# A change to a kernel

A Trainium2 kernel in raw Bass. Each change is traced through the code before it is run; then its result is given, and at the end why.

## The kernel

This version passes the check below. Parts that the changes do not touch are left out, as marked.

~~~python
from contextlib import ExitStack
import concourse.bass as bass
from concourse import mybir
F32 = mybir.dt.float32
BF16 = mybir.dt.bfloat16
ALU = mybir.AluOpType
ACT = mybir.ActivationFunctionType
AX = mybir.AxisListType
P = 128
SEQ = 512
NT = SEQ // P
HD = 8
NH = 16
SLOT = 64
SPLIT = 6
BIG = -1.0e30
SCALE = float(HD) ** -0.5
LN_EPS = 1e-5
OFF_DIAG = {0: (512, 384), 2: (896, 128), 1: (1024, 256)}
HEAD_COLS = 1280
def ds(start, size):
    return bass.ds(start, size)
def tile_of(T, b, t):
    return T[:, ds(NT * b + t, 1), :].rearrange("p a d -> p (a d)")
def grouped_attention(nc, C, XT, H, NB):
    VD = 8
    KV = 4
    KR = 6 * HD
    RING = 5
    BUF = 3
# ... lines 31 to 37 stand in the diff
            return ctx.enter_context(nc.sbuf_tensor("ga_" + name, shape, dt))
        def sem(name):
            own.append(nc.alloc_semaphore(name="ga_" + name))
            return own[-1]
        wq = sb("wq", [P, 2, P])
        wk = sb("wk", [P, 2 * KV * HD])
        wv = sb("wv", [P, KV * HD])
        wout = sb("wout", [P, P])
        lnw = sb("lnw", [P, 1])
        rope = sb("rope", [P, 2, SEQ])
        k_rope = sb("k_rope", [2 * KV * HD, SEQ])
        pair_sum = sb("pair_sum", [2 * KV * HD, KV * HD])
        stats = sb("stats", [P, NT, 6])
        mv = sb("mv", [P, NT, 2])
        rstd = sb("rstd", [P, 4, NT])
        xn = sb("xn", [P, NT, P])
        xnT = sb("xnT", [P, SEQ])
        rotA = sb("rotA", [P, SEQ])
        rotB = sb("rotB", [P, SEQ])
        rotK = sb("rotK", [2 * KV * HD, SEQ])
        restK = sb("restK", [KV * HD, SEQ])
        partsQ = sb("partsQ", [P, 3, SEQ], BF16)
        partsK = sb("partsK", [KV * HD, 3, SEQ], BF16)
        qT = sb("qT", [P, BUF, 8, SEQ], BF16)
        kT = sb("kT", [P, BUF, KV, SEQ], BF16)
        V = sb("V", [P, BUF, NT, KV, 32])
        PT = sb("PT", [P, RING, 2, HEAD_COLS])
        bm = sb("bm", [P, NH, 9])
        mx = sb("mx", [P, NT, NH])
        mp = sb("mp", [P, NT, 2, 3, 8], BF16)
        mT = sb("mT", [48, SEQ], BF16)
        oT = sb("oT", [P, SEQ])
        rsum = sb("rsum", [P, 4 * NT])
        y = sb("y", [P, NT, P])
        yT = sb("yT", [P, SEQ])
# ... lines 73 to 80 stand in the diff
        w_loaded = sem("w_loaded")
        w_scaled = sem("w_scaled")
        ones_ready = sem("ones_ready")
        zeroed = sem("zeroed")
        stats_ready = sem("stats_ready")
        xn_ready = sem("xn_ready")
        h_ready = sem("h_ready")
        xT_filled = sem("xT_filled")
        xT_copied = sem("xT_copied")
        q_filled = sem("q_filled")
        qs_filled = sem("qs_filled")
        kk_filled = sem("kk_filled")
        k_summed = sem("k_summed")
        v_filled = sem("v_filled")
        v_taken = sem("v_taken")
        cos_done = sem("cos_done")
        sin_done = sem("sin_done")
        kk_done = sem("kk_done")
        k_taken = sem("k_taken")
        rotated = sem("rotated")
        q_two = sem("q_two")
        k_two = sem("k_two")
        q_split = sem("q_split")
        k_split = sem("k_split")
        q_stored = sem("q_stored")
        k_stored = sem("k_stored")
        m_stored = sem("m_stored")
        q_loaded = sem("q_loaded")
        k_loaded = sem("k_loaded")
        m_loaded = sem("m_loaded")
        max_filled = sem("max_filled")
        max_taken = sem("max_taken")
        shift_ready = sem("shift_ready")
        m_turned = sem("m_turned")
        mT_copied = sem("mT_copied")
        scored = sem("scored")
        probs = sem("probs")
        av_ready = sem("av_ready")
        o_copied = sem("o_copied")
        o_turned = sem("o_turned")
        o_used = sem("o_used")
        y_ready = sem("y_ready")
        yT_filled = sem("yT_filled")
        yT_copied = sem("yT_copied")
        proj_filled = sem("proj_filled")
        sum_done = sem("sum_done")
# ... lines 127 to 132 stand in the diff
                if taken[0] is not None:
                    pe.wait_ge(*taken[0])
            def turn_x(c):
                bank_free()
                pe.wait_ge(xn_ready, c + 1)
                for t in range(NT):
                    last = pe.transpose(M[:, t * P:(t + 1) * P], xn[:, t, :], C["ident"][:, :])
                last.then_inc(xT_filled, 1)
                taken[0] = (xT_copied, c + 1)
            def project_q(c):
                bank_free()
                pe.matmul(M[:, :], wq[:, 0, :], xnT[:, :], start=True, stop=True
                          ).then_inc(q_filled, 1)
                taken[0] = (cos_done, c + 1)
            def project_qs(c):
                bank_free()
                pe.matmul(M[:, :], wq[:, 1, :], xnT[:, :], start=True, stop=True
                          ).then_inc(qs_filled, 1)
                taken[0] = (sin_done, c + 1)
            def project_kk(c):
                bank_free()
                pe.matmul(M[0:2 * KV * HD, :], wk[:, :], xnT[:, :], start=True, stop=True
                          ).then_inc(kk_filled, 1)
                taken[0] = (kk_done, c + 1)
            def sum_k(c):
                bank_free()
                pe.matmul(M[0:KV * HD, :], pair_sum[:, :], rotK[:, :], start=True, stop=True
                          ).then_inc(k_summed, 1)
                taken[0] = (k_taken, c + 1)
            def project_v(c):
                bank_free()
                for t in range(NT):
                    last = pe.matmul(M[:, t * 32:(t + 1) * 32], xnT[:, t * P:(t + 1) * P], wv[:, :],
                                     start=(t == 0), stop=(t == NT - 1), skip_group_check=True)
                last.then_inc(v_filled, 1)
                taken[0] = (v_taken, c + 1)
            def turn_max(c):
                bank_free()
                pe.wait_ge(shift_ready, c + 1)
                for t in range(NT):
                    last = pe.transpose(Mb[0:48, t * P:(t + 1) * P],
                                        mp[:, t, :, :, :].rearrange("p i j h -> p (i j h)"),
                                        C["identb"][:, :])
                last.then_inc(m_turned, 1)
                taken[0] = (mT_copied, c + 1)
            def turn_o(b, g):
                bank_free()
                pe.wait_ge(o_copied, 4 * b + g + 1)
                for t in range(NT):
                    last = pe.transpose(M[:, t * P:(t + 1) * P], oT[:, t * P:(t + 1) * P],
                                        C["ident"][:, :])
                last.then_inc(o_turned, 1)
                taken[0] = (o_used, 4 * b + g + 1)
            def turn_y(p):
                bank_free()
                pe.wait_ge(y_ready, p + 1)
                for t in range(NT):
                    last = pe.transpose(M[:, t * P:(t + 1) * P], y[:, t, :],
                                        C["ident"][:, :])
                last.then_inc(yT_filled, 1)
                taken[0] = (yT_copied, p + 1)
            def project_out(p):
                bank_free()
                for t in range(NT):
                    last = pe.matmul(M[:, t * P:(t + 1) * P], yT[:, t * P:(t + 1) * P], wout[:, :],
                                     start=(t == 0), stop=(t == NT - 1), skip_group_check=True)
                last.then_inc(proj_filled, 1)
                taken[0] = (sum_done, p + 1)
            def operands(n, i, rows):
                pair, buf = n % 8, (n // 8) % BUF
                r = slice(64 * i, 64 * i + rows)
                return qT[r, buf, pair, :], kT[r, buf, pair // 2, :]
            def score(n, part):
# ... lines 206 to 221 stand in the diff
                            o, cols = LATER[j]
                            o, q0 = o - 512 * part, SEQ - cols
                        last = pe.matmul(bank[:, o:o + cols], k[:, j * P:(j + 1) * P],
                                         q[:, q0:q0 + cols], start=(part > 0),
                                         stop=(part > 0 or j == 3), skip_group_check=True)
                last.then_inc(scored, 1)
            def max_scores(n, part):
                u = 3 * n + part
# ... lines 230 to 247 stand in the diff
            def weigh(n, rounds):
                for r in rounds:
                    j, off = r // 2, r % 2
                    for c in range(4):
                        o, cols = LATER[j] if off else (j * P, P)
                        q0 = SEQ - cols if off else j * P
                        last = pe.matmul(O[32 * c:32 * c + 32, q0:q0 + cols],
                                         V[:, (n // 4) % BUF, j, n % 4, :],
                                         PT[:, (2 * n + c // 2) % RING, c % 2, o:o + cols],
                                         start=(r == 1), stop=(r == 6), skip_group_check=True)
                return last
            pe.wait_ge(w_scaled, 1)
            pe.wait_ge(zeroed, 1)
            for b in range(-3, NB + 1):
# ... lines 262 to 268 stand in the diff
                    if attending:
                        score(n, 0)
                    if s == 0 and exists(c2):
                        sum_k(c2)
                    if s == 1 and exists(c2):
                        project_v(c2)
                    if s == 4 and exists(p):
                        turn_y(p)
                    if s == 5 and exists(p):
                        project_out(p)
                    if s == 6 and exists(c3):
                        project_q(c3)
                    if s == 7 and exists(c3):
                        project_qs(c3)
                    if scanning:
                        max_scores(m, 0)
                    if weighing and s % 2 == 0:
                        pe.wait_ge(probs, 6 * group + 6)
                        if group:
                            pe.wait_ge(o_copied, group)
                        weigh(group, EARLY[0])
                    if weighing and s % 2 == 1:
                        weigh(group, DIAG[0])
                    if attending:
                        score(n, 1)
                    if scanning:
                        max_scores(m, 1)
                    if s == 0 and exists(p):
                        turn_o(p, 2)
                    if s == 2 and exists(p):
                        turn_o(p, 3)
                    if s == 3 and exists(c):
                        turn_max(c)
                    if s == 4 and exists(b):
                        turn_o(b, 0)
                    if s == 5 and exists(c3):
                        turn_x(c3)
                    if s == 6 and exists(b):
                        turn_o(b, 1)
                    if s == 7 and exists(c3):
                        project_kk(c3)
                    if attending:
                        score(n, 2)
                    if scanning:
                        max_scores(m, 2)
                    if weighing and s % 2 == 0:
                        weigh(group, EARLY[1])
                    if weighing and s % 2 == 1:
                        weigh(group, DIAG[1]).then_inc(av_ready, 1)
        def act_program(act):
            def copy_xT(c):
                act.wait_ge(xT_filled, c + 1)
                if c:
                    act.wait_ge(v_filled, c)
                act.activation(xnT[:, :], M[:, :], ACT.Copy).then_inc(xT_copied, 1)
            def copy_v(c):
                act.wait_ge(v_filled, c + 1)
                if c >= BUF:
                    act.wait_ge(av_ready, 4 * (c - BUF + 1))
                act.activation(V[:, c % BUF, :, :, 0:VD].rearrange("p t h d -> p (t h) d"),
                               M[:, 0:P].rearrange("p (a d) -> p a d", d=VD), ACT.Copy
                               ).then_inc(v_taken, 1)
            def copy_max(c):
                act.wait_ge(m_turned, c + 1)
                if c:
                    act.wait_ge(m_stored, 16 * c)
                act.activation(mT[:, :], Mb[0:48, 0:SEQ], ACT.Copy).then_inc(mT_copied, 1)
            def copy_o(b, g):
                n = 4 * b + g
                act.wait_ge(av_ready, n + 1)
                if n:
                    act.wait_ge(o_turned, n)
                act.activation(oT[:, :], O[:, :], ACT.Copy).then_inc(o_copied, 1)
            def copy_yT(p):
                act.wait_ge(yT_filled, p + 1)
                act.activation(yT[:, :], M[:, :], ACT.Copy).then_inc(yT_copied, 1)
            def exponentials(n, part):
                u = 3 * n + part
                act.wait_ge(scored, u + 1)
                if part == 0 and n >= RING:
# ... lines 349 to 355 stand in the diff
            for b in range(-3, NB + 1):
                p, c, c2, c3 = b - 1, b + 1, b + 2, b + 3
                for s in range(8):
                    n = 8 * b + s + 1
                    attending = 0 <= n < 8 * NB
                    if s == 0 and exists(p):
                        copy_o(p, 2)
                    if s == 2 and exists(p):
                        copy_o(p, 3)
                    if s == 4 and exists(b):
                        copy_o(b, 0)
                    if s == 6 and exists(b):
                        copy_o(b, 1)
                    if attending:
                        exponentials(n, 0)
                    if s == 1 and exists(c2):
                        copy_v(c2)
                    if s == 4 and exists(p):
                        copy_yT(p)
                    if attending:
                        exponentials(n, 1)
                    if s == 3 and exists(c):
                        copy_max(c)
                    if s == 5 and exists(c3):
                        copy_xT(c3)
                    if attending:
                        exponentials(n, 2)
        def pool_program(pool):
            def scales(c):
                pool.wait_ge(stats_ready, c + 1)
                pool.tensor_tensor(rstd[:, 0, :], mv[:, :, 1], C["ln_eps"][:, :], ALU.add)
                pool.drain()
                pool.tensor_tensor(rstd[:, 0, :], rstd[:, 0, :], C["half"][:, 0:NT], ALU.pow)
                pool.drain()
                pool.tensor_tensor(rstd[:, 1, :], mv[:, :, 1], rstd[:, 0, :], ALU.mult)
                pool.drain()
                pool.tensor_tensor(rstd[:, 1, :], rstd[:, 1, :], rstd[:, 0, :], ALU.mult)
                pool.drain()
                pool.tensor_tensor(rstd[:, 1, :], rstd[:, 1, :], C["ln_eps"][:, :], ALU.add)
                pool.drain()
                pool.tensor_tensor(rstd[:, 1, :], rstd[:, 1, :], C["half"][:, 0:NT], ALU.pow)
                pool.drain()
                pool.tensor_tensor(rstd[:, 2, :], rstd[:, 1, :], rstd[:, 0, :], ALU.mult)
                pool.drain()
            def normalise(c):
                if c:
                    pool.wait_ge(xT_filled, c)
                for t in range(NT):
                    last = pool.tensor_scalar(xn[:, t, :], tile_of(XT, c, t), mv[:, t, 0:1],
                                              rstd[:, 2, t:t + 1], ALU.subtract, ALU.mult)
                last.then_inc(xn_ready, 1)
            def residual(c):
                for t in range(NT):
                    last = pool.tensor_scalar(tile_of(H, c, t), tile_of(XT, c, t), mv[:, t, 0:1],
                                              rstd[:, 0, t:t + 1], ALU.subtract, ALU.mult)
                last.then_inc(h_ready, 1)
            def rotate(c):
                pool.wait_ge(sin_done, c + 1)
                pool.tensor_tensor(rotA[:, :], rotA[:, :], rotB[:, :], ALU.add).then_inc(rotated, 1)
            def third_q(c):
                pool.wait_ge(q_two, c + 1)
                pool.tensor_tensor(partsQ[:, 2, :], rotB[:, :], partsQ[:, 1, :], ALU.subtract
                                   ).then_inc(q_split, 1)
            def third_k(c):
                pool.wait_ge(k_two, c + 1)
                pool.tensor_tensor(partsK[:, 2, :], restK[:, :], partsK[:, 1, :], ALU.subtract
                                   ).then_inc(k_split, 1)
            def clip(p):
                pool.wait_ge(sum_done, p + 1)
                h = H[:, 4 * p:4 * p + 4, :]
                pool.tensor_scalar(h, h, 100.0, -100.0, ALU.min, ALU.max).then_inc(clipped, 1)
            pool.memset(kT[32:64, :, :, :], 1.0)
            pool.drain()
            pool.memset(kT[96:128, :, :, :], 1.0).then_inc(ones_ready, 1)
            pool.drain()
            for b in range(-3, NB + 1):
                p, c2, c3 = b - 1, b + 2, b + 3
                for s in range(8):
                    if s == 0 and exists(c2):
                        rotate(c2)
                    if s == 0 and exists(c2):
                        third_k(c2)
                    if s == 1 and exists(c2):
                        third_q(c2)
                    if s == 3 and exists(c3):
                        scales(c3)
                        normalise(c3)
                    if s == 5 and exists(c3):
                        residual(c3)
                    if s == 6 and exists(p):
                        clip(p)
            pool.wait_ge(clipped, NB)
        def dve_program(v):
            def measure(c):
                if c:
                    v.wait_ge(h_ready, c)
                for t in range(NT):
                    v.bn_stats(stats[:, t, :], tile_of(XT, c, t))
                v.drain()
                for t in range(NT):
                    last = v.bn_aggr(mv[:, t, :], stats[:, t, :])
                last.then_inc(stats_ready, 1)
            def cosines(c):
                v.wait_ge(q_filled, c + 1)
                v.tensor_tensor(rotA[:, :], M[:, :], rope[:, 0, :], ALU.mult).then_inc(cos_done, 1)
            def sines(c):
                v.wait_ge(qs_filled, c + 1)
                if c:
                    v.wait_ge(q_split, c)
                v.tensor_tensor(rotB[:, :], M[:, :], rope[:, 1, :], ALU.mult).then_inc(sin_done, 1)
            def rotate_k(c):
                v.wait_ge(kk_filled, c + 1)
                v.tensor_tensor(rotK[:, :], M[0:2 * KV * HD, :], k_rope[:, :], ALU.mult
                                ).then_inc(kk_done, 1)
            def split_k(c):
                v.wait_ge(k_summed, c + 1)
                if c:
                    v.wait_ge(k_stored, 48 * c)
                v.tensor_copy(partsK[:, 0, :], M[0:KV * HD, :])
                v.drain()
                v.tensor_tensor(restK[:, :], M[0:KV * HD, :], partsK[:, 0, :], ALU.subtract
                                ).then_inc(k_taken, 1)
                v.drain()
                v.tensor_copy(partsK[:, 1, :], restK[:, :]).then_inc(k_two, 1)
            def split_q(c):
                v.wait_ge(rotated, c + 1)
                if c:
                    v.wait_ge(q_stored, 48 * c)
                v.tensor_copy(partsQ[:, 0, :], rotA[:, :])
                v.drain()
                v.tensor_tensor(rotB[:, :], rotA[:, :], partsQ[:, 0, :], ALU.subtract)
                v.drain()
                v.tensor_copy(partsQ[:, 1, :], rotB[:, :]).then_inc(q_two, 1)
            def take_max(n, part):
                u = 3 * n + part
# ... lines 491 to 501 stand in the diff
                v.tensor_tensor(mx[:, 3, :], bm[:, :, 3], bm[:, :, 4], ALU.max)
                v.tensor_scalar(mx[:, 0, :], bm[:, :, 0], -1.0, None, ALU.mult)
                v.scalar_tensor_tensor(out=mx[:, 1, :], in0=bm[:, :, 1], scalar=1.0,
                                       in1=bm[:, :, 7], op0=ALU.mult, op1=ALU.max)
                v.scalar_tensor_tensor(out=mx[:, 2, :], in0=bm[:, :, 2], scalar=1.0,
                                       in1=bm[:, :, 8], op0=ALU.mult, op1=ALU.max)
                v.drain()
                v.tensor_tensor(mx[:, 3, :], mx[:, 3, :], bm[:, :, 5], ALU.max)
                v.drain()
                v.tensor_tensor(mx[:, 3, :], mx[:, 3, :], bm[:, :, 6], ALU.max)
                v.drain()
                v.tensor_scalar(mx[:, 1:4, :], mx[:, 1:4, :], -1.0, None, ALU.mult)
                v.drain()
                if c:
                    v.wait_ge(m_turned, c)
                full = mx[:, :, :].rearrange("p t (h i) -> p t i h", i=2)
                for j in range(3):
                    last = v.tensor_copy(mp[:, :, :, j, :], full)
                    if j < 2:
                        v.drain()
                        v.tensor_tensor(full, full, mp[:, :, :, j, :], ALU.subtract)
                        v.drain()
                last.then_inc(shift_ready, 1)
            def combine(b, g):
                v.wait_ge(o_turned, 4 * b + g + 1)
                o = M[:, :].rearrange("p (a d) -> p a d", d=32)
                v.reciprocal(rsum[:, :], o[:, :, VD])
                v.drain()
                if g == 0 and b:
                    v.wait_ge(yT_filled, b)
                lanes = y[:, :, 4 * VD * g:4 * VD * (g + 1)].rearrange("p t (c d) -> p t c d", d=VD)
                shares = rsum[:, :].rearrange("p (t c) -> p t c", t=NT).unsqueeze(3)
                last = v.tensor_tensor(lanes, o[:, :, 0:VD].rearrange("p (t c) d -> p t c d", t=NT),
                                       shares.to_broadcast([P, NT, 4, VD]), ALU.mult)
                last.then_inc(o_used, 1)
                if g == 3:
                    v.wait_ge(o_used, 4 * b + 4)
                    v.sem_inc(y_ready, 1)
            def add_out(p):
                v.wait_ge(proj_filled, p + 1)
                v.wait_ge(h_ready, p + 1)
                h = H[:, 4 * p:4 * p + 4, :]
                v.tensor_tensor(h, M[:, :].rearrange("p (t d) -> p t d", t=NT), h, ALU.add
                                ).then_inc(sum_done, 1)
            v.memset(V[:, :, :, :, :], 0.0)
            v.drain()
            v.memset(V[:, :, :, :, VD:VD + 1], 1.0).then_inc(zeroed, 1)
            v.wait_ge(w_loaded, 16 * 8)
            v.tensor_scalar(wq[:, :, :], wq[:, :, :], lnw[:, 0:1], None, ALU.mult)
            v.tensor_scalar(wk[:, :], wk[:, :], lnw[:, 0:1], None, ALU.mult)
            v.tensor_scalar(wv[:, :], wv[:, :], lnw[:, 0:1], None, ALU.mult).then_inc(w_scaled, 1)
# ... lines 553 to 559 stand in the diff
                    if s == 0 and exists(c2):
                        split_k(c2)
                    if s == 5 and exists(p):
                        add_out(p)
                    if s == 6 and exists(c3):
                        cosines(c3)
                    if s == 7 and exists(c3):
                        sines(c3)
                    if scanning:
                        take_max(m, 1)
                    if s == 0 and exists(c2):
                        split_q(c2)
                    if scanning:
                        take_max(m, 2)
                    if s == 0 and exists(p):
                        combine(p, 2)
                    if s == 2 and exists(p):
                        combine(p, 3)
                    if s == 2 and exists(c):
                        shift(c)
                    if s == 2 and exists(c3):
                        measure(c3)
                    if s == 4 and exists(b):
                        combine(b, 0)
                    if s == 6 and exists(b):
                        combine(b, 1)
                    if s == 7 and exists(c3):
                        rotate_k(c3)
        def sp_program(sp):
            def store_q(c):
                sp.wait_ge(q_split, c + 1)
                if c >= 2:
                    sp.wait_ge(q_loaded, 32 * (c - 1))
                sp.dma_start(stq[c % 2, :, 0:3, :], partsQ[:, 0:1, :].to_broadcast([P, 3, SEQ])
                             ).then_inc(q_stored, 16)
                sp.dma_start(stq[c % 2, :, 3:5, :], partsQ[:, 1:2, :].to_broadcast([P, 2, SEQ])
                             ).then_inc(q_stored, 16)
                sp.dma_start(stq[c % 2, :, 5:6, :], partsQ[:, 2:3, :]).then_inc(q_stored, 16)
            def store_k(c):
                sp.wait_ge(k_split, c + 1)
                if c >= 2:
                    sp.wait_ge(k_loaded, 32 * (c - 1))
                sp.dma_start(stk[c % 2, :, 0:3, :], partsK[:, 0:3, :]).then_inc(k_stored, 16)
                sp.dma_start(stk[c % 2, :, 3:5, :], partsK[:, 0:2, :]).then_inc(k_stored, 16)
                sp.dma_start(stk[c % 2, :, 5:6, :], partsK[:, 0:1, :]).then_inc(k_stored, 16)
            def load_q(c):
                sp.wait_ge(q_stored, 48 * (c + 1))
                if c >= BUF:
                    sp.wait_ge(scored, 24 * (c - BUF + 1))
                for e in range(2):
                    sp.dma_start(qT[64 * e:64 * e + KR, c % BUF, :, :],
                                 stq[c % 2].rearrange("(p e d) s n -> e (d s) p n", e=2, d=HD)[e]
                                 ).then_inc(q_loaded, 16)
            def load_k(c):
                sp.wait_ge(k_stored, 48 * (c + 1))
                for e in range(2):
                    sp.dma_start(kT[64 * e:64 * e + KR, c % BUF, :, :],
                                 stk[c % 2].rearrange("(g d) s n -> (d s) g n", d=HD)
                                 ).then_inc(k_loaded, 16)
            def store_max(c):
                sp.wait_ge(mT_copied, c + 1)
                if c >= 2:
                    sp.wait_ge(m_loaded, 32 * (c - 1))
                sp.dma_start(stm[c % 2], mT[:, :]).then_inc(m_stored, 16)
            def load_max(c):
                sp.wait_ge(m_stored, 16 * (c + 1))
                for e in range(2):
                    sp.dma_start(qT[64 * e + KR:64 * e + KR + 3, c % BUF, :, :],
                                 stm[c % 2].rearrange("(e j p) n -> e j p n", e=2, j=3)[e]
                                 ).then_inc(m_loaded, 16)
            sp.dma_start(wq[:, :, :], C["g_wq_dram"]).then_inc(w_loaded, 16)
            sp.dma_start(wk[:, :], C["g_wk_dram"]).then_inc(w_loaded, 16)
            sp.dma_start(wv[:, :], C["g_wv_dram"]).then_inc(w_loaded, 16)
            sp.dma_start(lnw[:, :], C["ln1w_dram"]).then_inc(w_loaded, 16)
            sp.dma_start(rope[:, :, :], C["g_rope_dram"]).then_inc(w_loaded, 16)
            sp.dma_start(k_rope[:, :], C["k_rope_dram"]).then_inc(w_loaded, 16)
            sp.dma_start(pair_sum[:, :], C["pair_sum_dram"]).then_inc(w_loaded, 16)
            sp.dma_start(wout[:, :], C["g_wout_dram"]).then_inc(w_loaded, 16)
            sp.wait_ge(ones_ready, 1)
            for b in range(-3, NB):
# ... lines 640 to 656 left out
def diff_attention(nc, C, XT, NB):
# ... lines 658 to 666 left out
    with ExitStack() as ctx:
        def sb(name, shape, dt=F32):
            return ctx.enter_context(nc.sbuf_tensor("da_" + name, shape, dt))
# ... lines 670 to 699 left out
        SX = ctx.enter_context(nc.psum_tensor("da_SX", [P, 2, 512], F32))
        SY = ctx.enter_context(nc.psum_tensor("da_SY", [P, 3, 512], F32))
        O = ctx.enter_context(nc.psum_tensor("da_O", [P, 512], F32))
        M = ctx.enter_context(nc.psum_tensor("da_M", [P, 2, 512], F32))
# ... lines 704 to 746 left out
        def pe_program(pe):
            def turn_x(c):
# ... lines 749 to 751 left out
                elif c == 1:
# ... lines 753 to 765 left out
            def project_qs(c):
                if c >= 2:
                    pe.wait_ge(o_used, 4 * (c - 2) + 2)
                elif c == 1:
# ... lines 770 to 873 left out
            def weigh(n, rounds):
                for r in rounds:
                    j, off = r // 2, r % 2
                    for c in range(4):
                        if off:
                            o, cols = later(c % 2)[j]
                        else:
                            o, cols = j * P, P
                        q0 = SEQ - cols if off else j * P
                        last = pe.matmul(O[32 * c:32 * c + 32, q0:q0 + cols],
                                         V[:, (n // 4) % 2, j, 2 * (n % 4) + c % 2, :],
                                         PT[:, (2 * n + c // 2) % RING, c % 2, o:o + cols],
# ... lines 886 to 954 left out
        def act_program(act):
# ... lines 956 to 965 left out
            def rms(c, x):
# ... lines 967 to 969 left out
                act.activation(rs[:, x, :], M[:, 1, :], ACT.Ln, scale=1.0 / HD,
                               bias=C["rms_eps"][:, 0:1]).then_inc(ss_taken[x], 1)
                act.drain()
                act.activation(rs[:, x, :], rs[:, x, :], ACT.Exp, scale=-0.5).then_inc(rs_ready[x], 1)
# ... lines 974 to 984 left out
            def exp_diagonal(n):
# ... lines 986 to 988 left out
                act.activation(PT[:, n % RING, :, 0:512], SX[:, :, :], ACT.Exp, scale=SCALE
                               ).then_inc(probs_x, 1)
            def exp_later(n):
                act.wait_ge(y_scored, n + 1)
                act.activation(PT[:, n % RING, :, 512:HEAD_COLS],
                               SY[:, :, :].rearrange("p a n -> p (a n)").rearrange(
                                   "p (i n) -> p i n", i=2), ACT.Exp, scale=SCALE
# ... lines 996 to 998 left out
            act.activation(lam_s[:, 2:4], lam_s[:, 0:2], ACT.Exp).then_inc(lam_exps, 1)
# ... lines 1000 to 1075 left out
        def dve_program(v):
# ... lines 1077 to 1157 left out
            v.tensor_reduce(lam_s[:, 0:2], lam[:, 0:4:2, :], AX.X, ALU.add).then_inc(lam_sums, 1)
# ... lines 1159 to 1270 left out
def expert_stage(nc, C, XT, H, NB):
    E, F = 8, 256
    FC = F // P
    with ExitStack() as ctx:
        def sb(name, shape, dt=F32):
            return ctx.enter_context(nc.sbuf_tensor("moe_" + name, shape, dt))
        def ps(name, shape, dt=F32):
            return ctx.enter_context(nc.psum_tensor("moe_" + name, shape, dt))
        def sem(name):
            return C["sems"].enter_context(nc.semaphore("moe_" + name))
# ... lines 1281 to 1321 left out
        def pe_program(pe):
# ... lines 1323 to 1334 left out
            def down(b, e, first):
                pe.wait_ge(a_ready, FC * (E * b + e) + FC)
                if not (first and e < 2):
# ... lines 1338 to 1346 left out
            def step(b, par, first, last_b):
                for e in range(E):
                    for f in range(FC):
                        if not (first and e == 0):
                            pe.wait_ge(a_ready, FC * (E * b + e) + f - 1)
                        elif f == 0:
# ... lines 1353 to 1357 left out
                    if e:
                        down(b, e - 1, first)
# ... lines 1360 to 1364 left out
                down(b, E - 1, first)
# ... lines 1366 to 1369 left out
        def act_program(act):
            def exps(c):
                act.wait_ge(top_ready, c + 1)
                act.activation(ex[:, :, :], ex[:, :, :], ACT.Exp).then_inc(ex_ready, 1)
# ... lines 1374 to 1376 left out
            def step(b, par, first, last_b):
                for e in range(E):
                    for f in range(FC):
                        n = FC * (E * b + e) + f
                        act.wait_ge(gu_filled, n + 1)
                        if not (first and e == 0):
# ... lines 1383 to 1392 left out
        def pool_program(pool):
# ... lines 1394 to 1403 left out
            def step(b, par, first, last_b):
# ... lines 1405 to 1408 left out
        def dve_program(v):
# ... lines 1410 to 1436 left out
            def weights(c, par):
# ... lines 1438 to 1448 left out
                v.tensor_reduce(esum[:, :], pick[:, :, :], AX.X, ALU.add)
# ... lines 1450 to 1465 left out
            def step(b, par, first, last_b):
                for e in range(E):
                    for f in range(FC):
                        n = FC * (E * b + e) + f
                        v.wait_ge(silu_ready, n + 1)
                        if not (first and e < 2):
# ... lines 1472 to 1509 left out
def ternary_weights(nc, C, ctx):
    def sb(name, shape):
        return ctx.enter_context(nc.sbuf_tensor("ff_" + name, shape, F32))
    W = {"wfc": sb("wfc", [P, 4, P]), "wpr": sb("wpr", [P, 512]), "uT": sb("uT", [16, 512]),
         "fbT": sb("fbT", [16, 16]), "vv": sb("vv", [16, P]), "gate": sb("gate", [P, 1])}
    return W, C["sems"].enter_context(nc.semaphore("ff_w_loaded"))
# ... lines 1516 to 1522 left out
def ternary_stage(nc, C, XT, XC, W, w_loaded, NB):
# ... lines 1524 to 1529 left out
    with ExitStack() as ctx:
        def sb(name, shape, dt=F32):
            return ctx.enter_context(nc.sbuf_tensor("ff_" + name, shape, dt))
        def ps(name, shape, dt=F32):
            return ctx.enter_context(nc.psum_tensor("ff_" + name, shape, dt))
        def sem(name):
            return C["sems"].enter_context(nc.semaphore("ff_" + name))
# ... lines 1537 to 1643 left out
        def act_program(act):
# ... lines 1645 to 1658 left out
            for b in range(NB):
                for k in range(KC):
# ... lines 1661 to 1663 left out
                    elif b:
# ... lines 1665 to 1687 left out
        def dve_program(v):
# ... lines 1689 to 1739 left out
            v.tensor_reduce(scl[:, 0:KC], wfc[:, :, :], AX.X, ALU.add, apply_absolute_value=True)
# ... lines 1741 to 1757 left out
            v.tensor_reduce(scl[:, 4:5], wpr[:, :], AX.X, ALU.add, apply_absolute_value=True)
# ... lines 1759 to 1793 left out
def to_channels(nc, C, XT, XC, NB):
    with ExitStack() as ctx:
        def sb(name, shape, dt=F32):
            return ctx.enter_context(nc.sbuf_tensor("tc_" + name, shape, dt))
        def sem(name):
            return C["sems"].enter_context(nc.semaphore("tc_" + name))
# ... lines 1800 to 1803 left out
        M = ctx.enter_context(nc.psum_tensor("tc_M", [P, 2, 512], F32))
# ... lines 1805 to 1809 left out
        def pe_program(pe):
            def step(b, par, first, last_b):
# ... lines 1812 to 1819 left out
        def act_program(act):
            def step(b, par, first, last_b):
# ... lines 1822 to 1825 left out
        def pool_program(pool):
            def step(b, par, first, last_b):
# ... lines 1828 to 1833 left out
        def dve_program(v):
# ... lines 1835 to 1843 left out
            def step(b, par, first, last_b):
# ... lines 1845 to 1863 left out
def linear_blocks(nc, C, XC, NBLK, NB):
# ... lines 1865 to 1868 left out
    with ExitStack() as ctx:
        def sb(name, shape, dt=F32):
            return ctx.enter_context(nc.sbuf_tensor("lb_" + name, shape, dt))
        def ps(name, shape, dt=F32):
            return ctx.enter_context(nc.psum_tensor("lb_" + name, shape, dt))
        def sem(name):
            return C["sems"].enter_context(nc.semaphore("lb_" + name))
# ... lines 1876 to 1971 left out
        def pe_program(pe):
# ... lines 1973 to 2003 left out
            def attention_out(i):
# ... lines 2005 to 2007 left out
                elif i == 1:
# ... lines 2009 to 2035 left out
            def down(i, k, projected):
                if k == 0:
# ... lines 2038 to 2040 left out
                    elif reused(i):
# ... lines 2042 to 2075 left out
        def act_program(act):
            def part(g, old, on):
                if on(1):
# ... lines 2079 to 2082 left out
                    act.activation(lt[:, :], fq[:, :], ACT.Ln, scale=ksum[:, 0:1],
# ... lines 2084 to 2087 left out
                    act.activation(rt[:, :], lt[:, :], ACT.Exp, scale=-1.0).then_inc(rt_ready, 1)
                elif on(0):
                    act.preload_act_table_set("natural_log_exp_and_others")
                    act.wait_ge(prm_ready, 1)
                if on(0):
# ... lines 2093 to 2095 left out
                    act.activation(eq[:, :], Q[:, :], ACT.Exp, bias=col(BQ, g)
# ... lines 2097 to 2100 left out
                    act.activation(ek[:, :], K[:, :], ACT.Exp, bias=col(BK, g)
# ... lines 2102 to 2261 left out
def layer_stack_kernel(nc, C):
    NB, NBLK = C["x_dram"].shape[0], C["bqkv_dram"].shape[0]
    NTILES = NB * NT
    with ExitStack() as sems, ExitStack() as ctx:
        def sb(name, shape, dt=F32):
            return ctx.enter_context(nc.sbuf_tensor(name, shape, dt))
        C = dict(C, sems=sems)
        XT = sb("XT", [P, NTILES, P])
        ident = sb("ident", [P, P])
        identb = sb("identb", [P, P], BF16)
# ... lines 2272 to 2275 left out
        C = dict(C, ident=ident, identb=identb, half=half, ln_eps=ln_eps, rms_eps=rms_eps, iota8=iota8)
        const_loaded = ctx.enter_context(nc.semaphore("const_loaded"))
        masks_loaded = ctx.enter_context(nc.semaphore("masks_loaded"))
        with ExitStack() as actx:
            cos = actx.enter_context(nc.sbuf_tensor("cos", [P, NT, HD], F32))
            masks = actx.enter_context(nc.sbuf_tensor("masks", [P, 2, P], F32))
            maskT = actx.enter_context(nc.sbuf_tensor("maskT", [P, 512], BF16))
            maskQ = actx.enter_context(nc.sbuf_tensor("maskQ", [P, 512], BF16))
            sins = actx.enter_context(nc.sbuf_tensor("sins", [P, 2, NT, HD], F32))
            with nc.Block() as block:
# ... lines 2286 to 2294 left out
                def _(v):
# ... lines 2296 to 2299 left out
                    v.tensor_copy(identb[:, :], ident[:, :])
                    for i, m in enumerate((maskT, maskQ)):
                        v.tensor_copy(m[:, :].rearrange("p (a n) -> p a n", a=NT),
                                      masks[:, i:i + 1, :].to_broadcast([P, NT, P]))
            A = dict(C, cos=cos, maskT=maskT, maskQ=maskQ)
            diff_attention(nc, A, XT, NB)
            H = actx.enter_context(nc.sbuf_tensor("H", [P, NTILES, P], F32))
            grouped_attention(nc, A, XT, H, NB)
            expert_stage(nc, C, XT, H, NB)
        W, ff_loaded = ternary_weights(nc, C, ctx)
        C = dict(C, ff_weights=W, ff_loaded=ff_loaded)
        with nc.sbuf_tensor("XC", [P, NB, SEQ], F32) as XC:
# ... lines 2312 to 2376 left out
    C, feed = {"lambda_init": 0.8 - 0.6 * float(np.exp(-0.3))}, {}
# ... lines 2378 to 2386 left out
~~~

## The check

Each version is built for the chip and then run in the instruction-level simulator with its race detector on. The run must end, and the outputs must be finite and agree with the reference within bounds. A version can fail by a data race, a semaphore race, a deadlock, NaN or inf, wrong values, a read of memory that it has not written, or a refusal by the build. The simulator fills memory that was never written with NaN and refuses most reads of bytes that still belong to an earlier tile.

## Change 1, to the kernel above

~~~diff
--- before.py
+++ after.py
@@ -31,7 +31,8 @@
     LATER = {0: (512, 384), 2: (896, 128), 1: (1024, 256)}
     EARLY = ((1,), (3, 5))
     DIAG = ((0, 2), (4, 6))
-    LEAD_MAX = 13
+    AHEAD = 12
+    LAST_MAX = 24 * NB - 1
     own = []
     with ExitStack() as ctx:
         def sb(name, shape, dt=F32):
@@ -73,8 +74,7 @@
         stq = nc.dram_tensor("ga_stq", (2, P, 6, SEQ), BF16, kind="Internal").ap()
         stk = nc.dram_tensor("ga_stk", (2, KV * HD, 6, SEQ), BF16, kind="Internal").ap()
         stm = nc.dram_tensor("ga_stm", (2, 48, SEQ), BF16, kind="Internal").ap()
-        SA = ctx.enter_context(nc.psum_tensor("ga_SA", [P, 4, 512], F32))
-        SM = ctx.enter_context(nc.psum_tensor("ga_SM", [P, 2, 512], F32))
+        S = ctx.enter_context(nc.psum_tensor("ga_S", [P, 6, 512], F32))
         O = ctx.enter_context(nc.psum_tensor("ga_O", [P, 512], F32))
         M = ctx.enter_context(nc.psum_tensor("ga_M", [P, 512], F32))
         Mb = M[:, :].bitcast(BF16)
@@ -127,6 +127,12 @@
         clipped = sem("clipped")
         def exists(c):
             return 0 <= c < NB
+        def score_banks(u):
+            first = 2 * (2 * u % 3)
+            return S[:, first:first + 2, :]
+        def max_banks(u):
+            first = 2 * ((2 * u + 1) % 3)
+            return S[:, first:first + 2, :]
         def pe_program(pe):
             taken = [None]
             def bank_free():
@@ -206,16 +212,20 @@
                 u = 3 * n + part
                 if n % 8 == 0 and part == 0:
                     pe.wait_ge(m_loaded, 32 * (n // 8 + 1))
-                if u >= 2:
-                    pe.wait_ge(probs, u - 1)
+                max_before = u + 3 * AHEAD - 2
+                if max_before <= LAST_MAX:
+                    pe.wait_ge(max_taken, max_before + 1)
+                else:
+                    pe.wait_ge(probs, u - 2)
+                banks = score_banks(u)
                 if part == 0:
                     for i in range(2):
-                        pe.matmul(SA[:, 2 * (u % 2) + i, :], C["identb"][:, :], C["maskT"][:, :],
+                        pe.matmul(banks[:, i, :], C["identb"][:, :], C["maskT"][:, :],
                                   start=True, stop=False, skip_group_check=True)
                 for j in ((0, 1, 2, 3), (0, 2), (1,))[part]:
                     for i in range(2):
                         q, k = operands(n, i, KR + 3)
-                        bank = SA[:, 2 * (u % 2) + i, :]
+                        bank = banks[:, i, :]
                         if part == 0:
                             o, cols, q0 = j * P, P, j * P
                         else:
@@ -230,18 +240,22 @@
                 if n % 8 == 0 and part == 0:
                     pe.wait_ge(q_loaded, 32 * (n // 8 + 1))
                     pe.wait_ge(k_loaded, 32 * (n // 8 + 1))
-                if u:
-                    pe.wait_ge(max_taken, u)
+                score_before = u - 3 * AHEAD - 1
+                if score_before >= 0:
+                    pe.wait_ge(probs, score_before + 1)
+                elif u >= 3:
+                    pe.wait_ge(max_taken, u - 2)
+                banks = max_banks(u)
                 if part == 0:
                     for i in range(2):
-                        pe.matmul(SM[:, i, :], C["identb"][:, :], C["maskQ"][:, :], start=True,
+                        pe.matmul(banks[:, i, :], C["identb"][:, :], C["maskQ"][:, :], start=True,
                                   stop=False, skip_group_check=True)
                 for a, o in ((0, 0), (1, P), (2, 2 * P), (3, 3 * P)) if part == 0 else (
                         (3, 0), (1, 3 * P)) if part == 1 else ((2, 0),):
                     for i in range(2):
                         q, k = operands(n, i, KR)
                         k0, cols = (a * P, P) if part == 0 else (0, a * P)
-                        last = pe.matmul(SM[:, i, o:o + cols], q[:, a * P:(a + 1) * P],
+                        last = pe.matmul(banks[:, i, o:o + cols], q[:, a * P:(a + 1) * P],
                                          k[:, k0:k0 + cols], start=(part > 0),
                                          stop=(part > 0 or a == 3), skip_group_check=True)
                 last.then_inc(max_filled, 1)
@@ -262,7 +276,7 @@
                 p, c, c2, c3 = b - 1, b + 1, b + 2, b + 3
                 for s in range(8):
                     n = 8 * b + s + 1
-                    m = 8 * b + s + LEAD_MAX
+                    m = 8 * b + s + 1 + AHEAD
                     group = 4 * b + s // 2 - 1
                     attending, scanning = 0 <= n < 8 * NB, 0 <= m < 8 * NB
                     weighing = 0 <= group < 4 * NB
@@ -349,7 +363,7 @@
                     act.wait_ge(av_ready, (n - RING) // 2 + 1)
                 lo, hi = ((0, 512), (512, 1024), (1024, 1280))[part]
                 act.activation(PT[:, n % RING, :, lo:hi],
-                               SA[:, 2 * (u % 2):2 * (u % 2) + 2, 0:hi - lo], ACT.Exp, scale=SCALE
+                               score_banks(u)[:, :, 0:hi - lo], ACT.Exp, scale=SCALE
                                ).then_inc(probs, 1)
             act.preload_act_table_set("natural_log_exp_and_others")
             act.wait_ge(zeroed, 1)
@@ -491,11 +505,11 @@
                 v.wait_ge(max_filled, u + 1)
                 h = 2 * (n % 8)
                 if part == 2:
-                    v.tensor_reduce(bm[:, h:h + 2, 8], SM[:, :, 0:256], AX.X, ALU.max
+                    v.tensor_reduce(bm[:, h:h + 2, 8], max_banks(u)[:, :, 0:256], AX.X, ALU.max
                                     ).then_inc(max_taken, 1)
                 else:
                     v.tensor_reduce(bm[:, h:h + 2, 4 * part:4 * part + 4],
-                                    SM[:, :, :].rearrange("p i (a n) -> p i a n", n=P), AX.X,
+                                    max_banks(u).rearrange("p i (a n) -> p i a n", n=P), AX.X,
                                     ALU.max).then_inc(max_taken, 1)
             def shift(c):
                 v.drain()
@@ -553,7 +567,7 @@
             for b in range(-3, NB + 1):
                 p, c, c2, c3 = b - 1, b + 1, b + 2, b + 3
                 for s in range(8):
-                    m = 8 * b + s + LEAD_MAX
+                    m = 8 * b + s + 1 + AHEAD
                     scanning = 0 <= m < 8 * NB
                     if scanning:
                         take_max(m, 0)
~~~

### Trace

1. The diff, hunk by hunk.
 - Constants: `LEAD_MAX = 13` becomes `AHEAD = 12`, and `LAST_MAX = 24 * NB - 1` is new.
 - PSUM: `SA` (4 banks) and `SM` (2 banks) become one `S` (6 banks).
 - `score_banks` and `max_banks` give pairs of banks `(2u)%3` and `(2u+1)%3`.
 - `score`: the wait `probs >= u-1` becomes `max_taken` or `probs >= u-2`; the destination is the rotating pair.
 - `max_scores`: the wait `max_taken >= u` becomes `probs >= score_before+1` or `max_taken >= u-2`; the destination rotates.
 - PE loop and DVE loop: `m = 8*b + s + 1 + AHEAD`.
 - `exponentials` and `take_max` read the rotating pairs.

2. Space and the lead. `S` is [128, 6, 512] fp32, 6 banks of 2 KiB, the sum of the old 4 and 2; with `O` and `M` that makes 8. The lead 1 + 12 = 13 equals the old constant, so the placement of `shift(c)` at s = 2 still follows m = 8b+15, the last head of block b+1. Both settle at once.

3. Does the rotation keep two users of a pair apart? PE issues score u, then max u+36, then score u+1. Numbering these positions 2u and 2u+1, and since 36 is a multiple of 3, the pair is position mod 3. Score u=0: pair 0; max 36: pair 73%3=1; score 1: pair 2; max 37: pair 75%3=0. The user before score u is position 2u-3, which is max u+34, and `max_before = u + 3 * AHEAD - 2` is u+34. The user before max u is score u-37, and `score_before = u - 3 * AHEAD - 1` is u-37. Both match.

4. The ends of the rotation. Before scores exist, max u follows max u-3 in its pair; `pe.wait_ge(max_taken, u - 2)` means takes 0..u-3 are done. At u=37, score 0 owned pair 0 and `probs >= 1` is asked. Once `max_before` passes `LAST_MAX`, score u follows score u-3, and `pe.wait_ge(probs, u - 2)` covers exponentials 0..u-3; that score itself waited for the older max in the pair. With these waits the evacuation by ACT or DVE precedes each PE overwrite, and two engines never hold one bank together. The question of a bank conflict is answered by these two branches.

5. Operands. `max_banks(u)` is [128, 2, 512], and its rearrangement into (a n) with n = 128 gives four blocks, as `SM` did. One PSUM input per DVE reduce is legal. Part 2 reads only columns 0:256, written by the `(2, 0)` matmul with `cols` = 256. Scores in part 1 write 0:512 (384 + 128) and in part 2 write 0:256, the widths that `hi - lo` reads. `start=(part > 0)` on the second matmul of part 1 clears bits but no data; the written parts are single writes, so nothing is lost.

6. Are the new waits able to be met? `max_scores` now makes PE wait on ACT, which it did not before. In iteration n, with m = n+12:
 - max(m,0): score_before = 3n-1, so exp(n-1, 2) must be done.
 - max(m,1): score_before = 3n, so exp(n, 0) must be done.
 - max(m,2): score_before = 3n+1, so `probs >= 3n+2`, exp(n, 1) must be done.
 ACT's own order per iteration is `copy_o`, `exponentials(n, 0)`, `copy_v` or `copy_yT`, `exponentials(n, 1)`, `copy_max` or `copy_xT`, `exponentials(n, 2)`. Each thing ACT waits for ahead of exp(n,1) must therefore be issued by PE before max(m,2).

7. Candidates, one by one. `copy_yT(p)` at s = 4 waits `yT_filled`, issued by `turn_y` before max(m,0): met. `copy_o(b, 0)` at s = 4 waits `av_ready >= 4b+1`; group 4b is finished at s = 3: met. exp(n,0) waits `av_ready >= (n-5)//2+1`; for n = 8b+1 that is 4b-1, finished at s = 7 of the preceding block: met.

8. `copy_v(c2)` at s = 1 has two waits. `v_filled` comes from `project_v`, before max(m,0). The other is `if c >= BUF: act.wait_ge(av_ready, 4 * (c - BUF + 1))`. With c2 = b+2 and BUF = 3 the value is 4b. Which PE instruction makes `av_ready` 4b? Group 4b-1 does; by `group = 4 * b + s // 2 - 1` it is weighed at s = 0 and s = 1, and its increment is `weigh(group, DIAG[1]).then_inc(av_ready, 1)`, the last line of PE's s = 1 body, after `max_scores(m, 2)`.

9. With numbers, b = 1, s = 1: n = 10, m = 22, c2 = 3, group = 3. PE reaches max(22,2), u = 68, score_before = 31, and waits `probs >= 32`, the end of exp(10,1). ACT has done exp(10,0), so `probs` is 31, and stands in `copy_v(3)` on `av_ready >= 4`. `av_ready` is 3, and the fourth increment lies behind PE's wait. Neither queue can go on: ScalarE's queue is strict FIFO, and PE's semaphore wait holds the later matmuls in its stream.

10. Was this closed before? The old max(22,2) waited only on `max_taken`, and old score(10,2) asked `probs >= u-1 = 31`, that is exp(10,0), which ACT does before `copy_v`. So PE reached the `DIAG[1]` weighing. The change moved the dependency one exponential later, across `copy_v`.

11. The condition is `exists(c2)` with c2 = 3, so NB of at least 4, and m = 22 < 8 NB. NB comes from `x_dram`, whose shape is left out. The guards `c >= BUF` and the three-deep `qT`, `kT` and `V` point to more than three blocks, though this is not proof.

12. DVE side, briefly. Score(n,2) waits for take(m,0) of the same iteration, the first thing DVE does there; score(n,0) and score(n,1) wait for takes of the previous iteration. No cycle arises.

13. Weighing: bank reuse is sound and ordered; the one fault is the cycle PE max(22,2) → ACT exp(10,1) → `copy_v(3)` → PE `weigh(3, DIAG[1])`. It does not depend on timing once NB is 4 or more. The forecast is a deadlock; only a batch of three or fewer would let the version through.

Verdict before the run: it deadlocks (chance of passing: 10 in 100).

### Result

The version deadlocked.

~~~text
DeadlockException: Deadlock detected!
simulate(): machine quiescent with 49 timeline(s) still parked — deadlock:
  core 0 I-16904: parked on SemWait { wait: SyncWait { sync_type: semaphore, id: 139, ant_name: Some("ga_av_ready"), wait_mode: sem_ge_imm, wait_value: Some(4), wait_reg: None }, receive_overhead_ns: 8 }
  core 0 I-18183: parked on SemWait { wait: SyncWait { sync_type: semaphore, id: 106, ant_name: Some("ga_stats_ready"), wait_mode: sem_ge_imm, wait_value: Some(5), wait_reg: None }, receive_overhead_ns: 35 }
  core 0 I-18896: parked on SemWait { wait: SyncWait { sync_type: semaphore, id: 132, ant_name: Some("ga_max_filled"), wait_mode: sem_ge_imm, wait_value: Some(69), wait_reg: None }, receive_overhead_ns: 7 }
[cut]
~~~

## Trying a fix

Step 9 found it: the printed `ga_av_ready` wait for 4 is `copy_v(3)`, and `ga_max_filled` 69 is DVE's take for u = 68, which PE withholds. The second line, `ga_stats_ready` 5, is Pool's knock-on wait. The message is cut. `copy_v` must follow `exponentials(n, 1)`.

~~~diff
--- before.py
+++ after.py
@@ -383,10 +383,10 @@
                     if attending:
                         exponentials(n, 0)
-                    if s == 1 and exists(c2):
-                        copy_v(c2)
                     if s == 4 and exists(p):
                         copy_yT(p)
                     if attending:
                         exponentials(n, 1)
+                    if s == 1 and exists(c2):
+                        copy_v(c2)
                     if s == 3 and exists(c):
                         copy_max(c)
~~~

exp(10,1) now raises `probs` to 32 before `copy_v(3)`, so PE passes max(22,2) and weighs group 3. PE next needs `v_taken` in `turn_o(p, 3)` at s = 2, after that increment. The other ACT waits ahead of each exponential are all fed earlier on PE. M, V and `xnT` keep their waits, and no space is added. The remaining risk is a race in the bank rotation that the deadlock hid. Chance of passing: 90 in 100.

The patched version passed the check.

The run confirms that the new ACT order ends the deadlock and that no race was hidden in the bank rotation; the patched version was not run on a chip. The patch cures the fault and keeps the rotation. It gives up `copy_v` ahead of `exponentials(n, 1)`, so `M` stays held past it. The `DIAG[1]` weighing ahead of `max_scores(m, 2)` would also break the cycle. "all fed earlier on PE" is false: `copy_max` also waits on `m_stored`, which SP raises.

## Why change 1 failed

The deciding rule is the code's wait cycle: an in-order queue must not wait for a result that stands behind its own later increment. Before the change, `max_scores` did not wait on ACT, and the wait of score(10,2) stopped at exp(10,0), which ACT issues ahead of `copy_v`. The hang page of the Trainium skill lists unsatisfiable semaphore waits as a cause of hangs, so a chip would hang too (not run).

The trace in hindsight. The forecast was right, and by the real cause: steps 8 and 9 decided it, and they hold. Step 11 left NB open, since its shape is left out; the wait for `ga_stats_ready` of 5 is `scales(4)`, so NB is at least 5 and the condition holds. Step 10 names what protected `copy_v` in the passing kernel. The trace named no second fault, and the patched version showed none.

To carry over. When a bank rotation makes PE wait on a later ACT result, list every wait that ACT meets before that result, and check that no matching increment, from whichever engine, stands behind PE's new wait, directly or through a wait of another queue.
